# A change to a kernel

A Trainium2 kernel in raw Bass. Each change is traced through the code before it is run; then its result is given, and at the end why.

## The inputs

From the reference program:

~~~python
kernel_name = 'mk_seq_preln_d1_jaxref_r4_e4cb5b'
~~~

The reference program's inputs, by name, type and shape:

~~~text
L0_attn_x: float32 [8, 1024, 256]
L0_attn_ln1_g: float32 [256]
L0_attn_ln1_b: float32 [256]
L0_attn_ln2_g: float32 [256]
L0_attn_ln2_b: float32 [256]
L0_attn_Wr: float32 [256, 256]
L0_attn_Ww: float32 [256, 256]
L0_attn_Wk: float32 [256, 256]
L0_attn_Wv: float32 [256, 256]
L0_attn_Wo: float32 [256, 256]
L0_attn_time_decay: float32 [256]
L0_attn_time_first: float32 [256]
L0_attn_Wkey: float32 [1024, 256]
L0_attn_Wval: float32 [256, 1024]
L0_attn_Wrec: float32 [256, 256]
L0_ffn_expert_sel: float32 [32, 256]
L0_ffn_keys: float32 [32, 256, 128]
L0_ffn_values: float32 [32, 128, 256]
~~~

## The kernel

This version passes the check below. Parts that the changes do not touch are left out, as marked.

~~~python
from contextlib import ExitStack
import numpy as np
import concourse.bass as bass
from concourse import mybir
F32 = mybir.dt.float32
F32R = mybir.dt.float32r
BF16 = mybir.dt.bfloat16
U32 = mybir.dt.uint32
I32 = mybir.dt.int32
ALU = mybir.AluOpType
ACT = mybir.ActivationFunctionType
AX_X = mybir.AxisListType.X
P = 128
LN_EPS = 1e-5
WKV_EPS = 1e-8
B, S, D, F = 8, 1024, 256, 1024
E, DE, TOPK = 32, 128, 4
N = B * S
TILE = 512
NT = N // TILE
J = TILE // P
# ... lines 22 to 44 stand in the diff
    if isinstance(count, int) and count <= 0:
        return
    eng.wait_ge(sem, count)
def program(nc, x, w_time, w_out, w_rec, w_key, w_val, ln_params, decay_in, sel_in, expert_in,
            consts_in, out, lists, expert_rows, residual):
    with ExitStack() as whole:
        def sem(name):
            return whole.enter_context(nc.semaphore(name))
# ... lines 53 to 63 stand in the diff
        HALF = E * W * 4
        arena_at = -(-nc.sbuf_base // 32) * 32
        keep("arena", [P, 2, E * W])
        assert nc.sbuf_base == arena_at + 2 * HALF
        experts_w = nc.alloc_sbuf_tensor_at("experts_w", [P, 2, E, W], F32R, offset=arena_at)
# ... lines 69 to 94 stand in the diff
    def shared(half, name, shape, dt=F32R):
        start = taken[half]
        taken[half] += int(np.prod(shape)) * 4
        assert taken[half] <= g["HALF"]
# ... lines 99 to 124 left out
    loaded = {n: sem(f"loaded_{n}") for n in "consts t k v o r ln decay sel".split()}
# ... lines 126 to 130 left out
    setup_v = sem("setup_v")
    KRING = 4
# ... lines 133 to 149 left out
    rows = sb("rows", [P, 2, J, ROW])
# ... lines 151 to 161 left out
    gate = sb("gate", [P, J, E])
    top8 = sb("top8", [P, J, 8])
    top8_at = sb("top8_at", [P, J, 8], U32)
    chosen = sb("chosen", [P, J * TOPK, E])
    mask = sb("mask", [P, J, E], BF16)
# ... lines 167 to 174 stand in the diff
    blocks_i = sb("blocks_i", [P, E], I32)
    blocks = sb("blocks", [P, E])
    upto = sb("upto", [P, E])
# ... lines 178 to 181 left out
    pe_, pb, pf, pt = (kr[:, n, 0:NBLOCKS] for n in range(KRING))
    pr = kr[:, 0, TILE // 2:TILE // 2 + NBLOCKS]
    ps = mix.enter_context(nc.psum_tensor("ps", [P, 8, 512], F32))
    TR, PR, VAL, MISC = 0, 2, 4, 6
    PLAN = PR
    def per(n):
        return [sem(s) for s in n.split()]
# ... lines 189 to 199 left out
    xn2_last_ready, xn1_ready, xn1t_ready, ku_ready, ev_ready, den_ready, num_ready, carry_ready, rden_ready, \
        thn_ready, \
        y_ready, xp_ready, xn2_ready, xn2t_ready, klo_ready, cm_ready, x1_ready, x3_ready = per(
            "xn2_last_ready xn1_ready xn1t_ready ku_ready ev_ready den_ready num_ready carry_ready rden_ready "
            "thn_ready "
            "y_ready xp_ready xn2_ready xn2t_ready klo_ready cm_ready x1_ready x3_ready")
    route_step, mask_ready, rank_used, place_ready, slot_ready = per(
# ... lines 207 to 212 stand in the diff
    experts_loaded = [sem(f"experts_loaded_{n}") for n in range(LOADS)]
    den2_ready, yprod_ready, xx_ready, placed_ready, scattered_q = per(
        "den2_ready yprod_ready xx_ready placed_ready scattered_q")
    def settled_on(eng, s, count):
        if isinstance(count, int):
            eng.wait_ge(s, count)
        else:
            with eng.register() as value:
                eng.reg_mov(value, count)
                eng.wait_ge(setup_v, 1)
                eng.wait_ge(s, value)
    def landed(eng, sems, p, pair, back, each=1):
        after(eng, sems[(p - back) % 2], 16 * each * (pair + (p - back) // 2 + 1))
    STEPS = NT + 3
# ... lines 227 to 230 left out
    def run(eng, step):
# ... lines 232 to 236 left out
        for t in range(NT - 2, STEPS):
            step(t, t % 2, t // 2)
    def part(n):
        return slice(n * PART, (n + 1) * PART)
    def fill(eng, first, end):
        eng.wait_ge(plan_counts, 1)
# ... lines 243 to 249 stand in the diff
        def _(sp):
            sp.dma_start(x_sb[:, 0], x[0:TILE, :].rearrange("(j p) d -> p j d", p=P)).then_inc(x_loaded[0], 16)
            for name, to, source in (("decay", decay[:], "decay_in"), ("ln", ln[:], "ln_params"),
                                     ("t", raw_t[:], "w_time"), ("consts", consts[:], "consts_in"),
                                     ("o", raw_o[:], "w_out"), ("k", raw_k[:], "w_key"),
# ... lines 255 to 264 stand in the diff
                    after(sp, xx_ready, t)
                    sp.dma_start(x_sb[:, 1 - p], x[bass.ds((t + 1) * TILE, TILE), :]
# ... lines 267 to 274 stand in the diff
                    sp.wait_ge(t2_ready, 2 * NT)
                    for n in range(LOADS):
# ... lines 277 to 285 stand in the diff
                for j in range(J):
                    mm = pe.transpose(ps[:, dst + k, j * P:(j + 1) * P], src[:, j, k * P:(k + 1) * P], ident)
                mm.then_inc(ready, 1)
# ... lines 289 to 303 left out
            def step(t, p, pair):
# ... lines 305 to 473 left out
        def _(act):
# ... lines 475 to 478 left out
            def ln_apply(n, dst, src, tile, ready, subtiles=J):
                act.wait_ge(rs_ready[n], tile + 1)
                for j in range(subtiles):
                    ins = act.activation(dst[:, j, :], src[:, j, :], ACT.Identity, scale=rs[:, n, j:j + 1],
                                         bias=shift_n[:, n, j:j + 1])
                ins.then_inc(ready, 1)
            def step(t, p, pair):
# ... lines 486 to 488 left out
                if isinstance(t, int) and t == 0:
# ... lines 490 to 493 left out
                    for k in range(KD):
                        ins = act.activation(wt_hi[:, :, k, :], raw_t[:, :, k, :], ACT.Identity,
                                             scale=ln[:, 0, k:k + 1])
# ... lines 497 to 561 left out
                if has_u:
# ... lines 563 to 565 left out
                    for h in range(2):
                        ins = act.activation(th_c[:, 2 * h:2 * h + 2, :],
# ... lines 568 to 570 left out
                if has_v:
                    act.wait_ge(logits_ready, V + 1)
                    after(act, mask_ready, V)
                    act.activation(eg[:], ps[:, PR, 0:J * E].rearrange("p (j e) -> p j e", j=J), ACT.Exp,
                                   scale=-1.0).then_inc(eg_ready, 1)
# ... lines 576 to 596 left out
        def _(dve):
            def settled(s, n):
                settled_on(dve, s, n)
            def ln_stats(n, src, tile):
                after(dve, rs_ready[n], tile)
                for j in range(J):
                    ins = dve.bn_stats(stats[:, n, j, :], src[:, j, :])
                ins.then_inc(stats_ready[n], 1)
            def ln_aggr(n, tile):
                settled(stats_ready[n], tile + 1)
                for j in range(J):
                    ins = dve.bn_aggr(mv[:, n, j, :], stats[:, n, j, :])
# ... lines 609 to 614 left out
            def split(hi, lo, raw, n):
                dve.wait_ge(split_hi, n + 1)
                dve.tensor_tensor(lo[:], raw[:], hi[:].bitcast(F32),
                                  ALU.subtract).then_inc(split_lo, 1)
            def split_experts(first, end):
                for n in range(first, end):
                    dve.wait_ge(experts_rounded, n + 1)
                    dve.tensor_tensor(experts_w[:, 1, part(n), :], experts_raw[:, part(n), :],
                                      experts_w[:, 0, part(n), :].bitcast(F32),
                                      ALU.subtract).then_inc(experts_split, 1)
# ... lines 625 to 627 left out
            def step(t, p, pair):
                has_t, has_u, has_v, has_next, _ = stages(t)
                U, V = t - 1, t - 2
# ... lines 631 to 637 stand in the diff
                    dve.tensor_copy(ones_bf[:], ones_f[:])
                    dve.tensor_copy(ones_rows[:], ones_f[0:BIAS_ROWS, :])
                    dve.tensor_copy(bias_columns[:], zeros[:, 0:KD * BIAS_ROWS].rearrange("p (k h) -> p k h", k=KD)
                                    ).then_inc(setup_v, 1)
                    dve.wait_ge(bias_done, 1)
                    dve.wait_ge(loaded["ln"], 16)
                    dve.tensor_copy(bias_t[:], ps[:, MISC, 0:8]).then_inc(setup_v, 1)
                    dve.wait_ge(setup_v, 2)
                    for row in (0, LO_ROW):
                        dve.tensor_copy(bias_columns[:, :, row], ln[:, 3, :])
                    dve.wait_ge(setup_v, 3)
                    dve.tensor_scalar(bias_t[:, 2:4], bias_t[:, 2:4], 0.5, None, ALU.mult).then_inc(setup_v, 1)
# ... lines 650 to 657 stand in the diff
                                                       wt_hi[:, :, k, :].bitcast(F32), ALU.mult, ALU.subtract)
                    ins.then_inc(split_lo, 1)
                    lo1(t)
                    split(wo_hi, wo_lo, raw_o, 1)
                if has_u:
                    dve.wait_ge(o_ready, U + 1)
                    landed(dve, x1_stored, p, pair, 3)
                    for j in range(J):
                        ins = dve.scalar_tensor_tensor(
                            xp[:, 1 - p, j, :], xn1[:, 1 - p, j, :], ratio[:, 1 - p, j:j + 1],
                            ps[:, MISC + j // 2, (j % 2) * D:(j % 2 + 1) * D], ALU.mult, ALU.add)
                    ins.then_inc(xp_ready, 1)
# ... lines 670 to 672 left out
                if has_v:
                    dve.wait_ge(thc_ready, V + 1)
                    dve.wait_ge(val_ready, V + 1)
                    for h in range(2):
                        part = th_c[:, 2 * h:2 * h + 2, :].rearrange("p j d -> p (j d)")
                        ins = dve.scalar_tensor_tensor(part, part, 1.0, ps[:, VAL + h, :], ALU.add, ALU.mult)
# ... lines 679 to 708 left out
                if has_v:
                    landed(dve, scattered, p, pair, 4, J * TOPK)
                    dve.wait_ge(rs_ready[2], V + 1)
                    for j in range(J):
                        ins = dve.tensor_scalar(rows[:, p, j, 0:D], xp[:, p, j, :], mv[:, 2, j, 0:1],
# ... lines 714 to 767 left out
                if has_t:
                    for m in range(KD):
                        dve.wait_ge(yhi_ready, 2 * t + m + 1)
                        dve.tensor_tensor(y_lo[:, m, :], th_r[:, m, :], y_hi[:, m, :].bitcast(F32),
                                          ALU.subtract).then_inc(y_ready, 1)
                if isinstance(t, int) and t == 0:
                    dve.wait_ge(setup_v, 5)
                    dve.tensor_copy(rec_bias[:], rec_bias_raw[:]).then_inc(setup_v, 1)
                    dve.wait_ge(setup_v, 6)
# ... lines 777 to 779 left out
                    for raw in (raw_k, raw_r):
                        for k in range(KD):
                            ins = dve.tensor_scalar(raw[:, k, :], raw[:, k, :], ln[:, 2, k:k + 1], None, ALU.mult)
                        ins.then_inc(folded, 1)
                    dve.wait_ge(loaded["v"], 16)
# ... lines 785 to 791 stand in the diff
                dve.wait_ge(eg_ready, V + 1)
                dve.tensor_scalar(eg[:], eg[:], 1.0, None, ALU.add).then_inc(route_step, 1)
                after_route(1)
                dve.reciprocal(gate[:], eg[:]).then_inc(route_step, 1)
                settled(route_step, RS * V + 2)
                for j in range(J):
                    ins = dve.max(top8[:, j, :], gate[:, j, :])
                ins.then_inc(route_step, 1)
                settled(route_step, RS * V + 3)
# ... lines 801 to 821 stand in the diff
            def route_slots(t, p, pair, V):
                dve.wait_ge(rank_ready, V + 1)
                dve.tensor_tensor(place[:], ps[:, TR, 0:J * E].rearrange("p (j e) -> p j e", j=J),
                                  list_end[:].unsqueeze(1).broadcast_to([P, J, E]),
                                  ALU.add).then_inc(place_ready, 1)
                dve.wait_ge(place_ready, V + 1)
                dve.tensor_tensor(list_end[:], ps[:, TR, J * E:(J + 1) * E], list_end[:],
                                  ALU.add).then_inc(rank_used, 1)
# ... lines 830 to 832 left out
                dve.tensor_reduce(slot_f[:], chosen[:], AX_X, ALU.add).then_inc(place_summed, 1)
# ... lines 834 to 836 left out
            def overflow():
                n = [0]
                def chained(ins):
                    n[0] += 1
                    ins.then_inc(over_step, 1)
                    dve.wait_ge(over_step, n[0])
# ... lines 843 to 860 left out
            def make_plan():
                n = [0]
                def chained(ins):
                    n[0] += 1
                    ins.then_inc(plan_step, 1)
                    dve.wait_ge(plan_step, n[0])
# ... lines 867 to 875 left out
                dve.tensor_scalar(passed[:], consts[0:E, C_BLOCK:C_END], column[:, 0:1], None, ALU.is_ge)
                dve.tensor_scalar(spread[:, 0, :], ones_bf[0:E, :], column[:, 1:2], None, ALU.mult)
                dve.tensor_scalar(spread[:, 1, :], ones_bf[0:E, :], column[:, 2:3], None,
                                  ALU.mult).then_inc(plan_counts, 1)
                dve.wait_ge(plan_counts, 3)
# ... lines 881 to 887 stand in the diff
                chained(dve.scalar_tensor_tensor(pt[:], pf[:], float(TILE), pt[:], ALU.mult, ALU.subtract))
                chained(dve.tensor_scalar(pt[:], pt[:], float(OVERFLOW - MAIN), None, ALU.add))
                chained(dve.scalar_tensor_tensor(pt[:], pb[:], float(MAIN // BLOCK), pt[:], ALU.is_ge, ALU.mult))
                chained(dve.tensor_tensor(pr[:], pr[:], pt[:], ALU.add))
                chained(dve.tensor_scalar(pt[:], pr[:], -1.0, float(EMPTY), ALU.mult, ALU.add))
                chained(dve.scalar_tensor_tensor(pt[:], pe_[:], float(E), pt[:], ALU.is_ge, ALU.mult))
                dve.tensor_tensor(plan_row[:], pr[:], pt[:], ALU.add).then_inc(plan_ready, 1)
            over_step = sem("over_step")
            place_summed = sem("place_summed")
# ... lines 897 to 900 left out
        def _(pool):
# ... lines 902 to 913 left out
            def ln0_scale(tile, q):
# ... lines 915 to 925 left out
                pool.tensor_scalar(ln_a[:, 0, :], ln_c[:], LN_EPS, 1.0, ALU.add, ALU.mult).then_inc(s, 1)
# ... lines 927 to 931 left out
                pool.tensor_tensor(rs[:, 0, :], ln_b[:], ln_d[:], ALU.mult).then_inc(s, 1)
                pool.wait_ge(s, L0 * tile + 7)
                pool.tensor_tensor(shift_n[:, 0, :], minus_mean[:, 0, :], rs[:, 0, :],
                                   ALU.mult).then_inc(rs_ready[0], 1)
            def split(n, hi, lo, raw):
                pool.wait_ge(split_hi, n + 3)
                pool.tensor_tensor(lo[:], raw[:], hi[:].bitcast(F32), ALU.subtract).then_inc(split_rest, 1)
            def scatter(t, q, first, last):
                if not stages(t)[4]:
# ... lines 941 to 947 stand in the diff
                        lists, bass.IndirectOffsetOnAxis(ap=slot[:, q, n:n + 1], axis=0),
                        rows[:, q, n // TOPK, :], None).then_inc(scattered[q], 16)
            def step(t, p, pair):
                has_t, has_u, has_v, has_next, _ = stages(t)
                U, V = t - 1, t - 2
                if isinstance(t, int) and t == 0:
                    ln0_scale(t, 0)
                if has_u:
                    ln_scale(1, U)
                    if isinstance(t, int) and U == 0:
                        split(1, wr_hi, wr_lo, raw_r)
                        split(2, wv_hi, wv_lo, raw_v)
                    pool.wait_ge(xn2_ready, U + 1)
                    pool.wait_ge(xn2_last_ready, U + 1)
                    pool.tensor_tensor(xp[:, 1 - p], xp[:, 1 - p], x_sb[:, 1 - p], ALU.add).then_inc(xx_ready, 1)
                scatter(t, 1 - p, 0, 2)
                if has_v:
                    ln_scale(2, V)
                if has_t:
                    for m in range(KD):
                        settled_on(pool, den_ready, 2 * t + m + 1)
                        pool.tensor_scalar(u[:, m, :], den[:, m, :], WKV_EPS, 2.0, ALU.add,
                                           ALU.mult).then_inc(den2_ready, 1)
                scatter(t, 1 - p, 2, 4)
                if has_next:
                    ln0_scale(t + 1, 1 - p)
                scatter(t, 1 - p, 4, 10)
                if has_t:
                    for m in range(KD):
                        pool.wait_ge(thn_ready, 2 * t + m + 1)
                        pool.wait_ge(rden_ready, 2 * t + m + 1)
                        pool.tensor_tensor(th_r[:, m, :], th_r[:, m, :], u[:, m, :],
                                           ALU.mult).then_inc(yprod_ready, 1)
                scatter(t, 1 - p, 10, 16)
                if isinstance(t, int) and t == 0:
                    split(0, wk_hi, wk_lo, raw_k)
                if has_v:
                    pool.wait_ge(place_ready, V + 1)
                    if isinstance(t, int) and V == NT - 1:
                        pool.wait_ge(over_done, 1)
                    pool.tensor_tensor(chosen[:].rearrange("p (j k) e -> p j k e", j=J),
                                       chosen[:].rearrange("p (j k) e -> p j k e", j=J),
                                       place[:].unsqueeze(2).broadcast_to([P, J, TOPK, E]),
                                       ALU.mult).then_inc(placed_ready, 1)
            run(pool, step)
            for done in scattered:
# ... lines 994 to 1001 stand in the diff
        return [sem(f"{name}_{i}") for i in range(n)]
    w = g["experts_w"]
    SLOTS = RING // 2
    keys = sb("keys", [P, SLOTS, 2, KD * DE], F32R)
    xr = sb("xr", [P, SLOTS, SUB, ROW])
# ... lines 1007 to 1012 stand in the diff
    XT, H, Y = 0, 2, 4
    rows_loaded = sems("rows_loaded", SLOTS)
    sent = sems("sent", RING)
    (xt_done, keys_ready, h_done, y_done, xhi_ready, x_ready, hhi_ready, h_ready, ycopy_ready, mark_ready,
     dest_ready) = (sem(n) for n in ("xt_done keys_ready h_done y_done xhi_ready x_ready hhi_ready "
                                     "h_ready ycopy_ready mark_ready dest_ready").split())
    def loop(eng, step, drain=0):
        for i in range(RING):
            step(i, i, 0)
        with eng.Fori(1, NBLOCKS // RING) as ring:
            for r in range(RING):
                step(RING * ring + r, r, ring)
        for i in range(NBLOCKS, NBLOCKS + drain):
            step(i, i % RING, i // RING)
    def settled_on(eng, s, n, also=None):
        if isinstance(n, int):
            eng.wait_ge(s, n)
            if also:
                eng.wait_ge(also, n)
        else:
            with eng.register() as value:
                eng.reg_mov(value, n)
                eng.wait_ge(plan_ready, 1)
                eng.wait_ge(s, value)
                if also:
                    eng.wait_ge(also, value)
    with nc.Block() as block:
        @block.sync
        def _(sp):
            def step(i, r, ring):
                after(sp, xt_done, i - SLOTS + 1)
                after(sp, mark_ready, i - SLOTS + 1)
                row = sp.value_load(plan_row[0:1, bass.ds(i, 1)], min_val=0, max_val=LIST_ROWS - BLOCK)
# ... lines 1046 to 1054 stand in the diff
                if not isinstance(i, int) or i < NBLOCKS:
                    pe.wait_ge(rows_loaded[r % SLOTS], 16 * (2 * ring + r // SLOTS + 1))
                    after(pe, x_ready, i - 1)
                    for k in range(KD):
                        for s in range(SUB):
                            mm = pe.transpose(ps[:, XT + r % 2, k * BLOCK + s * P:k * BLOCK + (s + 1) * P],
                                              xr[:, r % SLOTS, s, k * P:(k + 1) * P], ident)
                    mm.then_inc(xt_done, 1)
                if not isinstance(i, int) or i >= 2:
                    e = pe.value_load(plan_expert[0:1, bass.ds(i - 2, 1)], min_val=0, max_val=E - 1)
                q = (r - 1) % 2
                if not isinstance(i, int) or 1 <= i <= NBLOCKS:
                    pe.wait_ge(keys_ready, i)
                    pe.wait_ge(x_ready, i)
                    after(pe, h_ready, i - 2)
                    n = 0
                    for k in range(KD):
                        for half, m in ((0, xt_hi), (0, xt_lo), (1, xt_hi)):
                            mm = pe.matmul(ps[:, H + q, 0:BLOCK],
                                           keys[:, (r - 1) % SLOTS, half, k * DE:(k + 1) * DE],
                                           m[:, q, k, :], start=n == 0, stop=n == 3 * KD - 1)
                            n += 1
                    mm.then_inc(h_done, 1)
                q = (r - 2) % 2
                if not isinstance(i, int) or i >= 2:
                    pe.wait_ge(h_ready, i - 1)
                    after(pe, ycopy_ready, i - 3)
                    v_hi, v_lo = (w[:, h, bass.ds(e, 1), KD * DE:].rearrange("p a w -> p (a w)") for h in (0, 1))
                    for s in range(SUB):
                        cols = ps[:, Y + q, s * D:(s + 1) * D]
                        c = slice(s * P, (s + 1) * P)
                        pe.matmul(cols, h_hi[:, q, c], v_hi, start=True, stop=False)
                        pe.matmul(cols, h_hi[:, q, c], v_lo, start=False, stop=False)
                        mm = pe.matmul(cols, h_lo[:, q, c], v_hi, start=False, stop=True)
                    mm.then_inc(y_done, 1)
            loop(pe, step, drain=2)
        @block.scalar
        def _(act):
            def step(i, r, ring):
                q = r % 2
                if not isinstance(i, int) or i < NBLOCKS:
                    act.wait_ge(xt_done, i + 1)
                    after(act, h_done, i - 1)
                    act.activation(xt_hi[:, q].rearrange("p k b -> p (k b)"), ps[:, XT + q, :],
                                   ACT.Copy).then_inc(xhi_ready, 1)
                q = (r - 1) % 2
                if not isinstance(i, int) or 1 <= i <= NBLOCKS:
                    act.wait_ge(h_done, i)
                    after(act, y_done, i - 2)
                    act.activation(h_hi[:, q, :], ps[:, H + q, 0:BLOCK], ACT.Relu).then_inc(hhi_ready, 1)
                q = (r - 2) % 2
                if not isinstance(i, int) or i >= 2:
# ... lines 1107 to 1118 stand in the diff
                q, qh = r % 2, (r - 1) % 2
                a_block = not isinstance(i, int) or i < NBLOCKS
                if a_block:
                    if r == 0:
                        load_expert(i, r)
                    after(dve, h_done, i - SLOTS + 1)
                    dve.tensor_copy(keys[:, r % SLOTS], w[:, :, bass.ds(expert[r], 1), 0:KD * DE].rearrange(
# ... lines 1126 to 1133 stand in the diff
                                      ALU.subtract).then_inc(x_ready, 1)
                    if r < RING - 1:
                        load_expert(i + 1, r + 1)
                if not isinstance(i, int) or 1 <= i <= NBLOCKS:
                    dve.wait_ge(hhi_ready, i)
                    dve.scalar_tensor_tensor(h_lo[:, qh, :], ps[:, H + qh, 0:BLOCK], 0.0,
# ... lines 1140 to 1224 stand in the diff
    a = {n.removeprefix("L0_attn_").removeprefix("L0_ffn_"): np.asarray(v) for n, v in inputs.items()}
    def rows_first(w, k):
        return w.T.reshape(k, P, -1).transpose(1, 0, 2)
    consts = np.zeros((P, C_END), np.float32)
# ... lines 1229 to 1252 left out
    for name, v in laid.items():
        arrays[f"in_{name}"] = np.ascontiguousarray(v)
        args[name] = nc.dram_tensor(f"in_{name}", v.shape, mybir.dt.from_np(v.dtype), kind="ExternalInput").ap()
    args["out"] = nc.dram_tensor("out_dram", (N, D), F32, kind="ExternalOutput").ap()
    args["lists"] = nc.dram_tensor("lists", (LIST_ROWS, ROW), F32, kind="Internal").ap()
    args["expert_rows"] = nc.dram_tensor("expert_rows", (N * TOPK, D), F32, kind="Internal").ap()
    args["residual"] = nc.dram_tensor("residual", (N, D), F32, kind="Internal").ap()
# ... lines 1260 to 1262 left out
~~~

## The check

Each version is built for the chip and then run in the instruction-level simulator with its race detector on. The run must end, and the outputs must be finite and agree with the reference within bounds. A version can fail by a data race, a semaphore race, a deadlock, NaN or inf, wrong values, a read of memory that it has not written, or a refusal by the build. The simulator fills memory that was never written with NaN and refuses most reads of bytes that still belong to an earlier tile.

## Change 1, to the kernel above

~~~diff
--- before.py
+++ after.py
@@ -22,23 +22,26 @@
 KD = D // P
 KF = F // P
 assert S == 2 * TILE and D == 256
-ROW = D + TOPK
+GATE, OWNERS, TOKEN = D, D + TOPK, D + TOPK + 1
+ROW = TOKEN + 1
+BITS = E.bit_length() - 1
 BLOCK = 256
 SUB = BLOCK // P
 MAIN = N - TILE
 LIST = MAIN + BLOCK
 OVERFLOW = E * LIST
-EMPTY = OVERFLOW + TOPK * TILE
-LIST_ROWS = EMPTY + BLOCK
+EMPTY = MAIN
+LIST_ROWS = OVERFLOW + TOPK * TILE
 assert (TOPK + 1) * (MAIN + 1) > N * TOPK
 RING = 8
 NBLOCKS = -(-((N * TOPK - E) // BLOCK + E) // RING) * RING
-OUT_ROWS = N * TOPK
+SUMS = 2
+SUM_ROWS = N + BLOCK
+assert SUMS * SUM_ROWS <= N * TOPK
 W = KD * DE + D
 LOADS = 8
 PART = E // LOADS
-HEAD = 24
-SPACED = 2 * OUT_ROWS
+SPACED = 2 * N * TOPK
 C_IDENT, C_TRI, C_EXPERT, C_LIST, C_OUTROW, C_BLOCK = 0, 128, 256, 288, 320, 336
 C_END = C_BLOCK + NBLOCKS
 def after(eng, sem, count):
@@ -53,11 +56,10 @@
         def keep(name, shape, dt=F32):
             return whole.enter_context(nc.sbuf_tensor(name, shape, dt))
         consts = keep("consts", [P, C_END])
-        gates = keep("gates", [P, N // P, TOPK])
         list_end = keep("list_end", [P, E])
         count = keep("count", [P, E])
         full = keep("full", [P, E])
-        zeros = keep("zeros", [P, SUB * ROW])
+        padding = keep("padding", [P, SUB, ROW])
         ones_bf = keep("ones_bf", [P, P], BF16)
         tri_bf = keep("tri_bf", [P, P], BF16)
         ident = consts[:, C_IDENT:C_IDENT + P]
@@ -69,26 +71,25 @@
         experts_raw = nc.alloc_sbuf_tensor_at("experts_raw", [P, E, W], F32, offset=arena_at + HALF)
         plan_expert = keep("plan_expert", [P, NBLOCKS], I32)
         plan_row = keep("plan_row", [P, NBLOCKS], I32)
-        plan_mark = keep("plan_mark", [P, NBLOCKS])
+        plan_owner = keep("plan_owner", [P, NBLOCKS])
         fill_row = keep("fill_row", [P, E], I32)
         plan_ready = sem("plan_ready")
         with ExitStack() as mix:
             mix_phase(nc, mix, sem, locals())
-        resid_head = keep("resid_head", [P, HEAD, D])
-        resid_head_loaded = sem("resid_head_loaded")
         with ExitStack() as experts:
             expert_phase(nc, experts, sem, locals())
         with ExitStack() as combine:
             combine_phase(nc, combine, sem, locals())
 def mix_phase(nc, mix, sem, g):
-    x, out = g["x"], g["out"]
-    consts, gates, list_end, zeros = g["consts"], g["gates"], g["list_end"], g["zeros"]
+    x, sums = g["x"], g["expert_rows"]
+    consts, list_end, padding = g["consts"], g["list_end"], g["padding"]
+    zeros = padding[:, 0, 0:D]
     count, full = g["count"], g["full"]
     ones_bf, tri_bf, ident = g["ones_bf"], g["tri_bf"], g["ident"]
-    residual, lists = g["residual"], g["lists"]
+    lists = g["lists"]
     experts_w, experts_raw, plan_ready = g["experts_w"], g["experts_raw"], g["plan_ready"]
-    plan_expert, plan_row, plan_mark, fill_row = (g[n] for n in ("plan_expert", "plan_row", "plan_mark",
-                                                                 "fill_row"))
+    plan_expert, plan_row, plan_owner, fill_row = (g[n] for n in ("plan_expert", "plan_row", "plan_owner",
+                                                                  "fill_row"))
     def sb(name, shape, dt=F32):
         return mix.enter_context(nc.sbuf_tensor(name, shape, dt))
     taken = [0, 0]
@@ -167,8 +168,11 @@
     place = sb("place", [P, J, E])
     slot_f = sb("slot_f", [P, J * TOPK])
     slot = sb("slot", [P, 2, J * TOPK], U32)
-    out_row = sb("out_row", [P, J, TOPK])
+    token = sb("token", [P, J])
     expert = sb("expert", [P, J, TOPK])
+    weighted = sb("weighted", [P, J, TOPK])
+    packed = sb("packed", [P, J])
+    weights = sb("weights", [P, TOPK])
     full_before = sb("full_before", [P, E])
     shift = sb("shift", [P, E])
     over = sb("over", [P, J, E])
@@ -207,6 +211,7 @@
         "route_step mask_ready rank_used place_ready slot_ready")
     rs_ready = per("rs1_ready rs2_ready rs3_ready")
     ln_step = per("ln1_step ln2_step ln3_step")
+    padding_ready, sums_cleared = per("padding_ready sums_cleared")
     over_done, area_cleared = per("over_done area_cleared")
     plan_step, plan_counts, filled, experts_rounded, experts_split = per(
         "plan_step plan_counts filled experts_rounded experts_split")
@@ -243,7 +248,7 @@
         with eng.Fori(first, end) as e:
             row = eng.value_load(fill_row[0:1, bass.ds(e, 1)], min_val=0, max_val=OVERFLOW - BLOCK)
             eng.dma_start(lists[bass.ds(row, BLOCK), :].rearrange("(p s) c -> p (s c)", p=P),
-                          zeros[:]).then_inc(filled, 16)
+                          padding[:].rearrange("p s c -> p (s c)")).then_inc(filled, 16)
         eng.wait_ge(filled, 16 * E)
     with nc.Block() as block:
         @block.sync
@@ -255,10 +260,15 @@
                                      ("r", raw_r[:], "w_rec"), ("v", raw_v[:], "w_val"),
                                      ("sel", sel[:], "sel_in")):
                 sp.dma_start(to, g[source]).then_inc(loaded[name], 16)
-            sp.wait_ge(setup_v, 1)
-            for row in range(OVERFLOW, LIST_ROWS, BLOCK):
+            sp.wait_ge(padding_ready, 1)
+            for row in (EMPTY, *range(OVERFLOW, LIST_ROWS, BLOCK)):
                 sp.dma_start(lists[row:row + BLOCK, :].rearrange("(p s) c -> p (s c)", p=P),
-                             zeros[:]).then_inc(area_cleared, 16)
+                             padding[:].rearrange("p s c -> p (s c)")).then_inc(area_cleared, 16)
+            def clear(row):
+                sp.dma_start(sums[bass.ds(row, BLOCK), :].rearrange("(p s) d -> p s d", p=P),
+                             padding[:, :, 0:D]).then_inc(sums_cleared, 16)
+            for n in range(SUMS):
+                clear(n * SUM_ROWS + N)
             def step(t, p, pair):
                 has_t, has_u, has_v, has_next, _ = stages(t)
                 if has_next:
@@ -267,8 +277,11 @@
                                  .rearrange("(j p) d -> p j d", p=P)).then_inc(x_loaded[1 - p], 16)
                 if has_v:
                     after(sp, x1_ready, t - 1)
-                    sp.dma_start(residual[bass.ds((t - 2) * TILE, TILE), :]
+                    sp.dma_start(sums[bass.ds((t - 2) * TILE, TILE), :]
                                  .rearrange("(j p) d -> p j d", p=P), xp[:, p]).then_inc(x1_stored[p], 16)
+                    for n in range(1, SUMS):
+                        for h in range(TILE // BLOCK):
+                            clear((t - 2) * TILE + (n * SUM_ROWS + h * BLOCK))
                 if isinstance(t, int) and t == NT:
                     sp.wait_ge(o_ready, NT)
                     sp.wait_ge(xp_ready, NT)
@@ -277,9 +290,11 @@
                         sp.dma_start(experts_raw[:, part(n), :], g["expert_in"][:, part(n), :]
                                      ).then_inc(experts_loaded[n], 16)
             run(sp, step)
+            sp.wait_ge(area_cleared, 16 * ((LIST_ROWS - OVERFLOW) // BLOCK + 1))
             fill(sp, 0, E // 2)
             for stored in x1_stored:
                 sp.wait_ge(stored, 16 * NT // 2)
+            sp.wait_ge(sums_cleared, 16 * (SUMS + (SUMS - 1) * N // BLOCK))
         @block.tensor
         def _(pe):
             def transposes(dst, src, k, ready):
@@ -631,7 +646,8 @@
                 if isinstance(t, int) and t == 0:
                     dve.memset(minus_half[:], -0.5)
                     dve.memset(ones_f[:], 1.0)
-                    dve.memset(zeros[:], 0.0).then_inc(setup_v, 1)
+                    dve.memset(padding[:], 0.0).then_inc(setup_v, 1)
+                    dve.wait_ge(setup_v, 1)
                     dve.wait_ge(x_loaded[0], 16)
                     first_norm_stats(t, 0)
                     dve.wait_ge(setup_v, 1)
@@ -650,8 +666,15 @@
                     dve.wait_ge(loaded["consts"], 16)
                     dve.tensor_copy(tri_bf[:], consts[:, C_TRI:C_TRI + P])
                     dve.tensor_copy(list_end[:], consts[:, C_LIST:C_LIST + E])
-                    dve.tensor_copy(out_row[:], consts[:, C_OUTROW:C_OUTROW + J * TOPK]
-                                    .rearrange("p (j k) -> p j k", j=J))
+                    rows_of_p = consts[:, C_OUTROW:C_OUTROW + J * TOPK].rearrange("p (j k) -> p j k", j=J)[:, :, 0]
+                    dve.tensor_scalar(token[:], rows_of_p, float(-SPACED), 1.0 / TOPK, ALU.add, ALU.mult)
+                    for n in range(SUB):
+                        ins = dve.tensor_scalar(padding[:, n, TOKEN:ROW], consts[:, C_OUTROW:C_OUTROW + 1],
+                                                float(SUB) / TOPK, float(N + n) - float(SPACED * SUB) / TOPK,
+                                                ALU.mult, ALU.add)
+                    ins.then_inc(padding_ready, 1)
+                    for k in range(TOPK):
+                        dve.memset(weights[:, k:k + 1], float(E ** k))
                     dve.wait_ge(split_hi, 1)
                     for k in range(KD):
                         ins = dve.scalar_tensor_tensor(wt_lo[:, :, k, :], raw_t[:, :, k, :], ln[:, 0, k:k + 1],
@@ -785,7 +808,7 @@
                     dve.tensor_scalar(raw_v[:], raw_v[:], 0.5, None, ALU.mult).then_inc(folded, 1)
                 if has_v:
                     route_slots(t, p, pair, V)
-            RS = 7
+            RS = 9
             def route(t, p, pair, V):
                 def after_route(n):
                     dve.wait_ge(route_step, RS * V + n)
@@ -801,21 +824,24 @@
                 for j in range(J):
                     ins = dve.max_index(top8_at[:, j, :], top8[:, j, :], gate[:, j, :])
                 ins.then_inc(route_step, 1)
-                dve.tensor_copy(gates[:, bass.ds(V * J, J), :], top8[:, :, 0:TOPK])
+                dve.tensor_copy(rows[:, p, :, GATE:GATE + TOPK], top8[:, :, 0:TOPK])
                 after_route(4)
                 dve.tensor_copy(expert[:], top8_at[:, :, 0:TOPK]).then_inc(route_step, 1)
-                after_route(5)
-                dve.scalar_tensor_tensor(rows[:, p, :, D:ROW], expert[:], float(SPACED), out_row[:],
-                                         ALU.mult, ALU.add).then_inc(route_step, 1)
+                dve.tensor_copy(rows[:, p, :, TOKEN], token[:]).then_inc(route_step, 1)
                 after_route(6)
-                dve.tensor_scalar(out_row[:], out_row[:], float(TILE * TOPK), None, ALU.add)
+                dve.tensor_scalar(token[:], token[:], float(TILE), None, ALU.add)
+                dve.tensor_tensor(weighted[:], expert[:], weights[:].unsqueeze(1).broadcast_to([P, J, TOPK]),
+                                  ALU.mult).then_inc(route_step, 1)
+                after_route(7)
+                dve.tensor_reduce(packed[:], weighted[:], AX_X, ALU.add).then_inc(route_step, 1)
                 after(dve, placed_ready, V)
                 dve.tensor_tensor(
                     chosen[:].rearrange("p (j k) e -> p j k e", j=J),
                     consts[:, C_EXPERT:C_EXPERT + E].unsqueeze(1).unsqueeze(1).broadcast_to([P, J, TOPK, E]),
                     expert[:].unsqueeze(3).broadcast_to([P, J, TOPK, E]),
                     ALU.is_equal).then_inc(route_step, 1)
-                after_route(7)
+                after_route(9)
+                dve.tensor_copy(rows[:, p, :, OWNERS].bitcast(I32), packed[:])
                 with nc.allow_low_precision(reason="counts of 0 and 1 are exact"):
                     dve.tensor_reduce(mask[:], chosen[:].rearrange("p (j k) e -> p j e k", j=J), AX_X,
                                       ALU.add).then_inc(mask_ready, 1)
@@ -881,7 +907,7 @@
                 dve.tensor_copy(pe_[:], ps[:, PLAN, 0:NBLOCKS])
                 dve.tensor_tensor(pb[:], consts[:, C_BLOCK:C_END], ps[:, PLAN, 256:256 + NBLOCKS], ALU.subtract)
                 chained(dve.tensor_copy(pf[:], ps[:, PLAN + 1, 0:NBLOCKS]))
-                chained(dve.tensor_scalar(plan_mark[:], pe_[:], 1.0, float(SPACED), ALU.add, ALU.mult))
+                chained(dve.tensor_copy(plan_owner[:], pe_[:]))
                 chained(dve.tensor_scalar(plan_expert[:], pe_[:], float(E - 1), None, ALU.min))
                 chained(dve.tensor_scalar(pt[:], pe_[:], float(LIST), None, ALU.mult))
                 chained(dve.scalar_tensor_tensor(pr[:], pb[:], float(BLOCK), pt[:], ALU.mult, ALU.add))
@@ -941,7 +967,7 @@
                     return
                 if first == 0:
                     if isinstance(t, int) and t == NT + 2:
-                        pool.wait_ge(area_cleared, 16 * (LIST_ROWS - OVERFLOW) // BLOCK)
+                        pool.wait_ge(area_cleared, 16 * ((LIST_ROWS - OVERFLOW) // BLOCK + 1))
                     settled_on(pool, slot_ready, t - 2)
                 for n in range(first, last):
                     pool.indirect_dma_start(
@@ -994,8 +1020,8 @@
                 pool.wait_ge(done, 16 * NT // 2 * J * TOPK)
 def expert_phase(nc, scope, sem, g):
     ident, plan_ready = g["ident"], g["plan_ready"]
-    plan_expert, plan_row, plan_mark = g["plan_expert"], g["plan_row"], g["plan_mark"]
-    lists, expert_rows = g["lists"], g["expert_rows"]
+    plan_expert, plan_row, plan_owner = g["plan_expert"], g["plan_row"], g["plan_owner"]
+    lists, sums = g["lists"], g["expert_rows"]
     def sb(name, shape, dt=F32):
         return scope.enter_context(nc.sbuf_tensor(name, shape, dt))
     def sems(name, n):
@@ -1007,6 +1033,9 @@
     xt_hi, xt_lo = (sb(f"xt_{h}", [P, 2, KD, BLOCK], F32R) for h in ("hi", "lo"))
     h_hi, h_lo = (sb(f"h_{h}", [P, 2, BLOCK], F32R) for h in ("hi", "lo"))
     mark = sb("mark", [P, SUB, TOPK])
+    shifted, owner = (sb(name, [P, SUB, TOPK], I32) for name in ("shifted", "owner"))
+    owner_bit = sb("owner_bit", [P, TOPK], I32)
+    gate = sb("block_gate", [P, RING, SUB])
     dest = sb("dest", [P, RING, SUB], U32)
     y = sb("y", [P, RING, SUB, D])
     ps = scope.enter_context(nc.psum_tensor("ps2", [P, 8, 512], F32))
@@ -1046,9 +1075,6 @@
                 sp.dma_start(xr[:, r % SLOTS], lists[bass.ds(row, BLOCK), :].rearrange("(p s) c -> p s c", p=P)
                              ).then_inc(rows_loaded[r % SLOTS], 16)
             loop(sp, step)
-            sp.dma_start(g["resid_head"][:], g["residual"][0:HEAD * P, :].rearrange("(g p) d -> p g d", p=P)
-                         ).then_inc(g["resid_head_loaded"], 16)
-            sp.wait_ge(g["resid_head_loaded"], 16)
         @block.tensor
         def _(pe):
             def step(i, r, ring):
@@ -1107,12 +1133,20 @@
                     b = (r - 2) % RING
                     act.wait_ge(y_done, i - 1)
                     after(act, sent[b], 16 * SUB * (ring - 1 if r >= 2 else ring - 2) + 16 * SUB)
-                    act.activation(y[:, b].rearrange("p s d -> p (s d)"), ps[:, Y + q, :],
-                                   ACT.Copy).then_inc(ycopy_ready, 1)
+                    act.wait_ge(dest_ready, i - 2 + 1)
+                    for n in range(SUB):
+                        ins = act.activation(y[:, b, n, :], ps[:, Y + q, n * D:(n + 1) * D], ACT.Copy,
+                                             scale=gate[:, b, n:n + 1])
+                    ins.then_inc(ycopy_ready, 1)
             loop(act, step, drain=2)
         @block.vector
         def _(dve):
             expert = {}
+            owner_step, owner_bits_ready = sem("owner_step"), sem("owner_bits_ready")
+            for k in range(TOPK):
+                ins = dve.memset(owner_bit[:, k:k + 1], BITS * k)
+            ins.then_inc(owner_bits_ready, 1)
+            dve.wait_ge(owner_bits_ready, 1)
             def load_expert(i, r):
                 expert[r] = dve.value_load(plan_expert[0:1, bass.ds(i, 1)], min_val=0, max_val=E - 1)
             def step(i, r, ring):
@@ -1126,8 +1160,17 @@
                         "p h a w -> p (h a) w").bitcast(F32)).then_inc(keys_ready, 1)
                     dve.wait_ge(rows_loaded[r % SLOTS], 16 * (2 * ring + r // SLOTS + 1))
                     after(dve, dest_ready, i)
-                    dve.tensor_scalar(mark[:], xr[:, r % SLOTS, :, D:ROW], plan_mark[:, bass.ds(i, 1)], None,
-                                      ALU.subtract).then_inc(mark_ready, 1)
+                    dve.tensor_tensor(shifted[:], xr[:, r % SLOTS, :, OWNERS:TOKEN].bitcast(I32).broadcast_to([P, SUB, TOPK]),
+                                      owner_bit[:].unsqueeze(1).broadcast_to([P, SUB, TOPK]),
+                                      ALU.logical_shift_right).then_inc(owner_step, 1)
+                    dve.wait_ge(owner_step, 2 * i + 1)
+                    dve.tensor_scalar(owner[:], shifted[:], E - 1, None, ALU.bitwise_and).then_inc(owner_step, 1)
+                    dve.wait_ge(owner_step, 2 * i + 2)
+                    dve.scalar_tensor_tensor(mark[:], owner[:], plan_owner[:, bass.ds(i, 1)],
+                                             xr[:, r % SLOTS, :, GATE:OWNERS], ALU.is_equal, ALU.mult)
+                    after(dve, sent[r], 16 * SUB * ring)
+                    dve.tensor_scalar(dest[:, r, :], xr[:, r % SLOTS, :, TOKEN], float(r % SUMS * SUM_ROWS), None,
+                                      ALU.add).then_inc(mark_ready, 1)
                     dve.wait_ge(xhi_ready, i + 1)
                     dve.tensor_tensor(xt_lo[:, q].rearrange("p k b -> p (k b)"), ps[:, XT + q, :],
                                       xt_hi[:, q].rearrange("p k b -> p (k b)").bitcast(F32),
@@ -1140,85 +1183,58 @@
                                              h_hi[:, qh, :].bitcast(F32), ALU.max, ALU.subtract
                                              ).then_inc(h_ready, 1)
                 if a_block:
-                    after(dve, sent[r], 16 * SUB * ring)
                     dve.wait_ge(mark_ready, i + 1)
-                    dve.tensor_reduce(dest[:, r, :], mark[:], AX_X, ALU.min,
-                                      apply_absolute_value=True).then_inc(dest_ready, 1)
+                    dve.tensor_reduce(gate[:, r, :], mark[:], AX_X, ALU.add).then_inc(dest_ready, 1)
             loop(dve, step, drain=1)
         @block.gpsimd
         def _(pool):
             def step(i, r, ring):
+                before = r - SUMS
+                if before >= 0:
+                    pool.wait_ge(sent[before], 16 * SUB * (ring + 1))
+                elif not isinstance(ring, int):
+                    settled_on(pool, sent[before], 16 * SUB * ring)
                 settled_on(pool, ycopy_ready, i + 1, dest_ready)
                 for s in range(SUB):
                     pool.indirect_dma_start(
-                        expert_rows, bass.IndirectOffsetOnAxis(ap=dest[:, r, s:s + 1], axis=0), y[:, r, s, :],
-                        None, bounds_check=OUT_ROWS - 1, oob_is_err=False).then_inc(sent[r], 16)
+                        sums, bass.IndirectOffsetOnAxis(ap=dest[:, r, s:s + 1], axis=0), y[:, r, s, :],
+                        None, compute_op=ALU.add).then_inc(sent[r], 16)
             loop(pool, step)
             for r in range(RING):
                 pool.wait_ge(sent[r], 16 * SUB * NBLOCKS // RING)
 def combine_phase(nc, scope, sem, g):
-    gates, expert_rows, residual, out = g["gates"], g["expert_rows"], g["residual"], g["out"]
-    GROUPS = 2
-    STEPS = N // P // GROUPS
+    sums, out = g["expert_rows"], g["out"]
     DEPTH = 4
-    ye = scope.enter_context(nc.sbuf_tensor("ye", [P, DEPTH, GROUPS, TOPK, D], F32))
-    resid = scope.enter_context(nc.sbuf_tensor("resid", [P, DEPTH, GROUPS, D], F32))
-    ye_loaded = [sem(f"ye_loaded_{r}") for r in range(DEPTH)]
-    stored = [sem(f"stored_{r}") for r in range(DEPTH)]
-    resid_loaded = [sem(f"resid_loaded_{r}") for r in range(DEPTH)]
-    sum_step = sem("sum_step")
-    ADDS = TOPK * GROUPS
-    HEAD_RINGS = HEAD // GROUPS // DEPTH
-    assert HEAD % (GROUPS * DEPTH) == 0
-    def sum_of(i, r, head):
-        return g["resid_head"][:, bass.ds(i * GROUPS, GROUPS), :] if head else resid[:, r]
+    part = scope.enter_context(nc.sbuf_tensor("part", [P, DEPTH, SUMS, J * D], F32))
+    loaded = [sem(f"part_loaded_{r}") for r in range(DEPTH)]
+    stored = [sem(f"out_stored_{r}") for r in range(DEPTH)]
+    added = sem("added")
     with nc.Block() as block:
-        def loop(eng, step):
-            for i in range(DEPTH):
-                step(i, i, 0, True)
-            with eng.Fori(1, HEAD_RINGS) as ring:
-                for r in range(DEPTH):
-                    step(DEPTH * ring + r, r, ring, True)
-            with eng.Fori(HEAD_RINGS, STEPS // DEPTH) as ring:
-                for r in range(DEPTH):
-                    step(DEPTH * ring + r, r, ring, False)
         @block.sync
         def _(sp):
-            def step(i, r, ring, head):
-                tokens = GROUPS * P
-                after(sp, sum_step, ADDS * (i - DEPTH + 1))
-                sp.dma_start(ye[:, r], expert_rows[bass.ds(i * (tokens * TOPK), tokens * TOPK), :]
-                             .rearrange("(g p k) d -> p g k d", p=P, k=TOPK)).then_inc(ye_loaded[r], 16)
-                if not head:
-                    after(sp, stored[r], 16 * ring)
-                    sp.dma_start(resid[:, r], residual[bass.ds(i * tokens, tokens), :]
-                                 .rearrange("(g p) d -> p g d", p=P)).then_inc(resid_loaded[r], 16)
-            loop(sp, step)
+            for t in range(NT):
+                r = t % DEPTH
+                after(sp, stored[r], 16 * (t // DEPTH))
+                for n in range(SUMS):
+                    row = n * SUM_ROWS + t * TILE
+                    sp.dma_start(part[:, r, n, :], sums[row:row + TILE, :].rearrange("(p j) d -> p (j d)", p=P)
+                                 ).then_inc(loaded[r], 16)
         @block.vector
         def _(dve):
-            def step(i, r, ring, head):
-                dve.wait_ge(ye_loaded[r], 16 * (ring + 1))
-                if not head:
-                    dve.wait_ge(resid_loaded[r], 16 * (ring - HEAD_RINGS + 1))
-                for k in range(TOPK):
-                    for j in range(GROUPS):
-                        if k > 0:
-                            dve.wait_ge(sum_step, ADDS * i + (k - 1) * GROUPS + j + 1)
-                        acc = sum_of(i, r, head)[:, j, :]
-                        dve.scalar_tensor_tensor(
-                            acc, ye[:, r, j, k, :],
-                            gates[:, bass.ds(i * GROUPS + j, 1), k:k + 1].rearrange("p a b -> p (a b)"),
-                            acc, ALU.mult, ALU.add).then_inc(sum_step, 1)
-            loop(dve, step)
+            for t in range(NT):
+                r = t % DEPTH
+                dve.wait_ge(loaded[r], 16 * SUMS * (t // DEPTH + 1))
+                dve.tensor_tensor(part[:, r, 0, :], part[:, r, 0, :], part[:, r, 1, :], ALU.add
+                                  ).then_inc(added, 1)
         @block.scalar
         def _(act):
-            def step(i, r, ring, head):
-                act.wait_ge(sum_step, ADDS * (i + 1))
-                act.dma_start(out[bass.ds(i * (GROUPS * P), GROUPS * P), :].rearrange("(g p) d -> p g d", p=P),
-                              sum_of(i, r, head)).then_inc(stored[r], 16)
-            loop(act, step)
+            for t in range(NT):
+                r = t % DEPTH
+                act.wait_ge(added, t + 1)
+                act.dma_start(out[t * TILE:(t + 1) * TILE, :].rearrange("(p j) d -> p (j d)", p=P),
+                              part[:, r, 0, :]).then_inc(stored[r], 16)
             for r in range(DEPTH):
-                act.wait_ge(stored[r], 16 * STEPS // DEPTH)
+                act.wait_ge(stored[r], 16 * NT // DEPTH)
 def kernel(**inputs):
     import concourse.bacc as bacc
     from concourse.bass_utils import run_bass_kernel_spmd
~~~

### Trace

1. Hunks in order.
- Constants: ROW 260→262 (GATE 256..259, OWNERS 260, TOKEN 261), BITS, EMPTY=MAIN=7680, shorter `LIST_ROWS`, SUMS=2, SUM_ROWS=8448.
- `zeros` becomes `padding` [P,2,262]; `zeros` is now a 256-column view. `gates`, `resid_head` go; `plan_mark`→`plan_owner`.
- Mix: new `token`, `weighted`, `packed`, `weights`, `padding_ready`, `sums_cleared`; fill source changed.
- SP: padding writes, `clear`, x1 stored into `sums`, two new final waits.
- DVE setup: padding tokens, `weights`. Route: RS 7→9, new row fields. Plan: `plan_owner`. Pool: new `area_cleared` count.
- Experts: head load gone; `shifted`, `owner`, `owner_bit`, `gate`, `mark`, `dest`; activation scale; accumulating scatter with extra waits.
- Combine: rewritten, two partial sums.

2. Constants. SUMS*SUM_ROWS = 16896, below 32768. BITS = 6-1 = 5. SPACED stays 65536. NBLOCKS: 32736//256+32 = 159, rounded to 160, a multiple of 8. Mix space grows by tens of bytes per partition while `gates` gives back 1024. `resid_head` frees 24576 afterwards. Combine holds 4*2*1024*4 = 32768 bytes. No space concern.

3. Padding values. The old code formed `dest` as |expert*S + out_row - (pe+1)*S|, so `out_row` = S + 4*token + k. New `token` = (S+4(128j+p)-S)/4 = 128j+p. Padding token: (65536+4p)*0.5 + 8192+n-32768 = 8192+2p+n. With "(p s) c", row r receives N+r: 256 distinct ids. All are exact in fp32. The memset increments `setup_v` and `dve.wait_ge(setup_v, 1)` follows before the column writes. `padding_ready` comes after `loaded["consts"]`.

4. Does SP waiting on `padding_ready` block DVE? DVE before it needs x tile 0, ln, consts and `bias_done`; the visible loads are all issued before the SP wait. The `bias_done` producer is left out, as are any other uses of the narrower `zeros`; the only printed one takes 0:KD*BIAS_ROWS. Nothing printed forms a cycle.

5. Area counts. Rows: EMPTY plus 2048/256 = 8 overflow blocks, so 9. Both waits use 16*((2048)//256+1) = 144. EMPTY occupies rows 7680..7935 of list 0. Before the last tile no list exceeds 7680, and the plan moves blocks with pb >= 30 to `OVERFLOW - MAIN` plus `pf*TILE`. Could expert 0's fill collide with that block? `fill(sp, 0, E // 2)` runs after SP waits 144, so it is ordered.

6. Clears. Two tails, then for 16 tiles two blocks each: 34 DMAs, 544. The final wait is 16*(2+1*8192//256) = 544. Half 1 covers 8448..16639 plus tail 16640..16895; half 0 gets 0..8191 from x1 and tail 8192..8447. Every row is initialised, with no overlap. SP waits all of them and `x1_stored` before the block ends.

7. Route. Increments per tile: add 1, reciprocal 2, max 3, max_index 4, expert 5, row token 6, weighted 7, packed 8, chosen 9. RS = 9 agrees. Is `token` incremented while being copied? `after_route(6)` separates them. `weighted` reads `expert` after 6, hence after 5. `packed` reads `weighted` after 7. The OWNERS write reads `packed` after 9. The next tile's token copy follows the wait on 7, which was issued behind the token increment. Maximum packed value is below 2^20, so the fp32 sum and the conversion to int32 are exact. `weights` are 1, 32, 1024, 32768.

8. Are the row fields written over a scatter in flight? The wait `landed(dve, scattered, p, pair, 4, J * TOPK)` is printed before the normalised row write. The call site of `route` is left out. The gate copy now sits in the same function as the former D:ROW write, only a few instructions earlier, with no scatter wait between the two places. All 262 columns are written, and Pool takes them after `slot_ready`, which comes later on DVE.

9. Expert decode on DVE. `owner_bit` = 0,5,10,15, waited. At i=0: shift increments to 1, wait 1, and increments to 2, wait 2. At i=80: 161, 162. At i=159: 319, 320. Does shifting convert the bits? The Trainium skill's page on DVE scalar operands states raw-bit mode keeps logical shifts and AND exact; the immediate is a raw pattern, and 31 is passed as a Python int to an int32 operation. Builder encoding is not printed, which leaves a small risk. Then `is_equal` converts small integers to fp32, and multiplies the matching gate. `mark` WAR: `after(dve, dest_ready, i)`. `mark_ready` rides on the last read of `xr`, so SP may reuse the slot.

10. Padding gates. Padded rows have owners 0 and gates 0, so even for expert 0 the product is 0; empty blocks have owner 32, matching none. Row x is 0, and y times 0 is finite.

11. Ring slot reuse. `dest[:, r]` waits sent[r] ≥ 32*ring, covering block i-8. `gate[:, r]` is written afterwards; its earlier reader, ScalarE for block i-8, precedes that send through `ycopy_ready`. ScalarE for block i-2 waits `dest_ready` ≥ i-1, produced at the end of DVE step i-2. Does the moved `sent` wait deadlock? Block i-8 needs DVE only through step i-7, already issued. No cycle.

12. Activation operand. Copy with a [P,1] fp32 scale, two instructions over [P,256] halves of bank Y+q. The ScalarE page allows a per-partition pointer scale. Builder handling for Copy is not shown, a residual doubt.

13. Accumulation. Can two read-modify-writes meet? The DMA page warns that a competing write between read and write is lost, and duplicates in one DMA lose addends. Block i uses half i%2. r=2..7 waits sent[r-2] ≥ 32*(ring+1). For ring 1, r=0 waits sent[-2] = sent[6] ≥ 32, block 6 for block 8; r=1 uses sent[7]. At the last block, 159: r=7, ring 19, sent[5] ≥ 640, exactly block 157. Older blocks follow transitively. Neighbouring blocks use different halves. Inside a block each expert list names a token once, overflow regions are per full expert through `pf*TILE`, and padding ids are distinct; s=0 and s=1 therefore touch disjoint rows.

Does a row matching several owners count twice? Only the expert whose block is run matches, and its list holds the token once. Largest index: 8448+8447 = 16895, in bounds. The accumulate is issued from GpSimd, as required.

14. Overlap of fill with EMPTY can create repeated padding ids only when list 0 holds nearly 7680 rows, and those adds are zero to rows never read in combine.

15. Combine. Slot r gets two loads; DVE waits 32*(t//4+1). SP at t=4 waits stored[0] ≥ 16; at t=15 stored[3] ≥ 48. Later loads are not issued until the store lands, so partial counts cannot mix. `added` reaches 16; ScalarE finishes at stored ≥ 64, four stores each. Source and output both use natural row order with "(p j)", and x1 was placed as 128j+p, matching `token`.

16. Weighing. No printed line yields a race, a starved wait or a wrong index. The riskiest access is the accumulating scatter into `sums`; `pool.wait_ge(sent[before], 16 * SUB * (ring + 1))`, with the register form for r<2, closes it. Remaining doubt rests on builder handling of the integer immediate, the Copy scale and the accumulate argument, and on left-out users of `zeros`. The forecast is a pass.

Verdict before the run: it passes the check (chance of passing: 80 in 100).

### Result

The version passed the check. It also gave the right result on a Trainium2 chip.

## Why change 1 passed

A near version failed with a data race:

~~~text
RaceCondition: Single-core race (core 0)
READ(owner_bit) without proper synchronization with prior op WRITE(owner_bit) which is DVE instruction #1453, but this READ is only synchronized with DVE instructions through #1452.
Prior Instruction I-7750 : DVE Memset out=[dt.int32@owner_bit_set:[[4, 128], [1, 1]]] mode=Const constant=0 
Current Instruction I-7771 : DVE TensorTensor wait:S[rows_loaded_0]>=16 out=[dt.int32@shifted_set:[[8, 128], [1, 8]]] in=[dt.int32@xr_set+260:[[2096, 128], [262, 2], [0, 4]], dt.int32@owner_bit_set:[[4, 128], [0, 2], [1, 4]]] op=AluOpType.logical_shift_right  update:S[owner_step]++1
~~~

From that version to this one:

~~~diff
--- before.py
+++ after.py
@@ -1143,7 +1143,9 @@
         def _(dve):
             expert = {}
-            owner_step = sem("owner_step")
+            owner_step, owner_bits_ready = sem("owner_step"), sem("owner_bits_ready")
             for k in range(TOPK):
-                dve.memset(owner_bit[:, k:k + 1], BITS * k)
+                ins = dve.memset(owner_bit[:, k:k + 1], BITS * k)
+            ins.then_inc(owner_bits_ready, 1)
+            dve.wait_ge(owner_bits_ready, 1)
             def load_expert(i, r):
                 expert[r] = dve.value_load(plan_expert[0:1, bass.ds(i, 1)], min_val=0, max_val=E - 1)
~~~

`owner_bit` is new in this change. The DVE queue fills it with four memsets and then reads it in the first `logical_shift_right`. The version keeps this right with `ins.then_inc(owner_bits_ready, 1)` on the fourth memset and `dve.wait_ge(owner_bits_ready, 1)` before any block.

The near version lacked both. Its message names the pair: the memset I-7750 (constant 0, so k=0, DVE instruction #1453) and the TensorTensor I-7771, which reads `owner_bit` while synchronised only through #1452. The one wait printed on that read is `rows_loaded_0` >= 16. That covers the DMA into `xr` and says nothing of the memsets.

The deciding rule is that program order on DVE does not make a same-engine read-after-write safe. It comes from the skill page on the Vector engine, and the message agrees. One increment on the last memset serves all four because that queue is strict FIFO.

The other large risk is the accumulating scatter, where a competing write can be lost. Blocks alternate between the two halves of `sums`. The wait on `sent[before]`, or its register form for r < 2, orders block i behind block i-2. What happens without that wait is not run.

The trace in hindsight. The forecast was right. Step 9 met the deciding line only as "`owner_bit` = 0,5,10,15, waited", without naming the memset-to-shift hazard. Step 13 rightly closed the accumulate: sent[5] >= 640 for block 159, and sent[6] >= 32 for block 8.

Step 2 is loose: "grows by tens of bytes". The printed mix changes sum to 64+16+64+16+16-64 = 112 bytes, plus 16 for `padding`. It remains far below the 1024 returned.

Steps 4 and 8 rested partly on left-out lines: the `bias_done` producer, other users of `zeros`, and the call site of `route`. The simulator pass settles that the builder takes the integer immediate 31, the Copy scale and `compute_op`. The separate chip run gave right results.

To carry over. When a change adds a constant table filled by DVE memsets and read by a later DVE instruction, look for a semaphore increment on the last memset or on a later DVE compute instruction and a wait on it, or an explicit drain, before the first read. A wait on another operand's DMA does not cover the memsets unless the engine that issued that DMA had waited for them.
